# A change to a kernel

A Trainium2 kernel in raw Bass. Each change is traced through the code before it is run; then its result is given, and at the end why.

## The inputs

The reference program's inputs, by name, type and shape:

~~~text
x: float32 [8, 128, 512]
ctx_4096: float32 [8, 128, 512]
mask_BxSxS2_bk0: bool [8, 128, 128]
L0_attn_q_codes: int32 [512, 4096]
L0_attn_q_scales: float32 [4, 4096]
L0_attn_k_codes: int32 [512, 1024]
L0_attn_k_scales: float32 [4, 1024]
L0_attn_v_codes: int32 [512, 1024]
L0_attn_v_scales: float32 [4, 1024]
L0_attn_o_codes: int32 [4096, 512]
L0_attn_o_scales: float32 [32, 512]
L0_xattn_position_bias: float32 [32, 128, 128]
L0_xattn_ln_weight: float32 [512]
L0_xattn_w_q: float32 [4096, 512]
L0_xattn_w_k: float32 [4096, 512]
L0_xattn_w_v: float32 [4096, 512]
L0_xattn_w_out: float32 [512, 4096]
L0_ffn_gate_w: float32 [8, 512]
L0_ffn_lora_A: float32 [8, 64, 512]
L0_ffn_lora_B: float32 [8, 512, 64]
L1_attn_Wq: float32 [512, 512]
L1_attn_Wk: float32 [512, 128]
L1_attn_Wv: float32 [512, 128]
L1_attn_Wo: float32 [512, 512]
L1_xattn_Wq: float32 [512, 4096]
L1_xattn_bq: float32 [4096]
L1_xattn_Wkv: float32 [512, 2048]
L1_xattn_bkv: float32 [2048]
L1_xattn_Wo: float32 [4096, 512]
L1_xattn_bo: float32 [512]
L1_ffn_weight: float32 [512, 512]
L1_ffn_bias: float32 [512]
L1_ffn_lora_A: float32 [3, 16, 512]
L1_ffn_lora_B: float32 [3, 512, 16]
L1_ffn_lora_start_indices: int32 [4]
~~~

## The kernel

This version passes the check below. Parts that the changes do not touch are left out, as marked.

~~~python
import copy
from contextlib import ExitStack
import numpy as np
import concourse.bass as bass
from concourse import mybir
F32 = mybir.dt.float32
F32R = mybir.dt.float32r
I32 = mybir.dt.int32
U8 = mybir.dt.uint8
ALU = mybir.AluOpType
ACT = mybir.ActivationFunctionType
AX = mybir.AxisListType
# ... lines 13 to 18 left out
HALF = 4
TOK = HALF * S
# ... lines 21 to 26 left out
    return pe.matmul(out, stationary(LO), moving(HI), start=False, stop=last, skip_group_check=True)
def wait_count(eng, sem, count):
    if isinstance(count, int) and count <= 0:
        return
    eng.wait_ge(sem, count)
class Semaphores:
    def __init__(self, nc):
        self.nc, self.handles = nc, []
    def new(self, name):
        self.handles.append(self.nc.alloc_semaphore(name=name))
        return self.handles[-1]
    def clear(self):
        self.nc.clear_and_free_semaphores(self.handles)
        self.handles = []
        self.nc.all_engine_barrier()
def as_f32(ap):
    return ap.bitcast(F32)
class Moments:
    def __init__(self, ctx, nc, x):
        self.x = x
        self.stats = ctx.enter_context(nc.sbuf_tensor("moments_stats", [128, B, 6], F32))
        self.mean_var = ctx.enter_context(nc.sbuf_tensor("moments_mean_var", [128, B, 2], F32))
    def begin(self, sems, name):
        self.measured = sems.new(f"{name}_measured")
    def again(self, sems, name):
        other = copy.copy(self)
        other.begin(sems, name + "_again")
        return other
    def measure(self, dve, b, x_added, count):
        dve.wait_ge(x_added, count)
        dve.bn_stats(self.stats[:, b, :], self.x[:, b, :]).then_inc(self.measured, 1)
    def aggregate(self, dve, batches):
        for b in batches:
            dve.wait_ge(self.measured, b + 1)
            last = dve.bn_aggr(self.mean_var[:, b, :], self.stats[:, b, :])
        return last
class Norm:
    def __init__(self, ctx, sems, nc, name, moments, xT, scratch, banks, ident, rms_weight=None, rms_loaded=None):
        self.nc, self.moments, self.x, self.xT, self.scratch, self.banks, self.ident = nc, moments, moments.x, xT, scratch, banks, ident
        self.rms_weight, self.rms_loaded = rms_weight, rms_loaded
        self.factors = 1 if rms_weight is None else 2
        def small(n, shape):
            return ctx.enter_context(nc.sbuf_tensor(f"{name}_{n}", shape, F32))
        def sem(n):
            return sems.new(f"{name}_{n}")
        self.mean_var = moments.mean_var
        self.radicand = small("radicand", [128, self.factors, B])
        self.minus_half = small("minus_half", [128, self.factors, B])
        self.factor = small("factor", [128, self.factors, B])
        if rms_weight is not None:
            self.one_plus = small("one_plus", [128, B])
            self.mean_rstd = small("mean_rstd", [128, B])
            self.update_ready = sem("update_ready")
        self.moments_ready = sem("moments_ready")
        self.var_ready = sem("var_ready")
        self.radicand_ready = sem("radicand_ready") if rms_weight is not None else self.var_ready
        self.half_set = sem("half_set")
        self.factor_ready = sem("factor_ready")
        self.normed = sem("normed")
        self.transposed = sem("transposed")
        self.hi_ready = sem("xt_hi_ready")
        self.ready = sem("xt_ready")
    def statistics(self, dve, x_ready=None):
        for h in range(2):
            if x_ready is not None:
                for b in range(h * HALF, (h + 1) * HALF):
                    self.moments.measure(dve, b, x_ready[b], 16)
                self.moments.aggregate(dve, range(h * HALF, (h + 1) * HALF)).then_inc(self.moments_ready, 1)
                dve.wait_ge(self.moments_ready, h + 1)
            some = slice(h * HALF, (h + 1) * HALF)
            var, var_eps = self.mean_var[:, some, 1], self.radicand[:, 0, some]
            dve.tensor_scalar(var_eps, var, EPS, None, ALU.add).then_inc(self.var_ready, 1)
            if self.rms_weight is not None:
# ... lines 100 to 106 stand in the diff
            if b < B:
                if b % HALF == 0:
                    dve.wait_ge(self.factor_ready, b // HALF + 1)
                if b >= 2:
                    dve.wait_ge(self.transposed, b - 1)
                dve.tensor_scalar(self.scratch[:, b % 2, :], self.x[:, b, :], self.mean_var[:, b, 0:1],
                                  self.factor[:, self.factors - 1, b:b + 1], ALU.subtract, ALU.mult)\
# ... lines 114 to 119 stand in the diff
        dve.wait_ge(self.hi_ready, b + 1)
        if self.rms_weight is None:
            dve.tensor_tensor(self.xT[:, LO, :, tokens], bank, as_f32(self.xT[:, HI, :, tokens]), ALU.subtract)\
               .then_inc(self.ready, 1)
        else:
            for k in range(KT):
                last = dve.scalar_tensor_tensor(self.xT[:, LO, k, tokens], bank[:, k, :],
                                                self.rms_weight[:, k:k + 1],
                                                as_f32(self.xT[:, HI, k, tokens]), ALU.mult, ALU.subtract)
            last.then_inc(self.ready, 1)
    def update_x(self, dve):
        rstd = self.factor[:, 0, :]
        dve.tensor_scalar(self.one_plus[:], rstd, 1.0, None, ALU.add)
        dve.tensor_tensor(self.mean_rstd[:], self.mean_var[:, :, 0], rstd, ALU.mult).then_inc(self.update_ready, 1)
        dve.wait_ge(self.update_ready, 1)
        for b in range(B):
            last = dve.tensor_scalar(self.x[:, b, :], self.x[:, b, :], self.one_plus[:, b:b + 1],
                                     self.mean_rstd[:, b:b + 1], ALU.mult, ALU.subtract)
        last.then_inc(self.update_ready, 1)
        dve.wait_ge(self.update_ready, 2)
    def gpsimd(self, pool):
        pool.memset(self.minus_half[:], -0.5).then_inc(self.half_set, 1)
        pool.wait_ge(self.half_set, 1)
        for h in range(2):
            some = slice(h * HALF, (h + 1) * HALF)
            pool.wait_ge(self.radicand_ready, h + 1)
            pool.tensor_tensor(self.factor[:, :, some], self.radicand[:, :, some], self.minus_half[:, :, some],
                               ALU.pow).then_inc(self.factor_ready, 1)
    def tensor(self, pe, batches=range(B)):
        for b in batches:
            pe.wait_ge(self.normed, b + 1)
            if b >= 2:
                pe.wait_ge(self.ready, b - 1)
            for k in range(KT):
                last = pe.transpose(self.banks[:, b % 2, k * 128:(k + 1) * 128],
                                    self.scratch[:, b % 2, k * 128:(k + 1) * 128], self.ident[:])
            last.then_inc(self.transposed, 1)
    def scalar(self, act, batches=range(B)):
        if self.rms_weight is not None and batches[0] == 0:
            act.wait_ge(self.rms_loaded, 16)
        for b in batches:
            act.wait_ge(self.transposed, b + 1)
            bank = self.banks[:, b % 2, :].rearrange("p (k t) -> p k t", k=KT)
            tokens = slice(b * S, (b + 1) * S)
            if self.rms_weight is None:
                act.activation(self.xT[:, HI, :, tokens], bank, ACT.Copy).then_inc(self.hi_ready, 1)
            else:
                for k in range(KT):
                    last = act.activation(self.xT[:, HI, k, tokens], bank[:, k, :], ACT.Copy,
                                          scale=self.rms_weight[:, k:k + 1])
                last.then_inc(self.hi_ready, 1)
class Plan:
    PER_HALF = 6
    def __init__(self, shared_kv):
        self.shared_kv = shared_kv
        if shared_kv:
            self.heads, self.kv_heads, self.unit_batches = 4, 1, 1
            self.tasks = [("q", 0), ("k", 0), ("q", 1), ("q", 2), ("q", 3), ("v", 0)]
            self.phases = [[0, 1], [2, 3], [4], [5]]
            self.splits = {1: [("q", 0), ("k", 0)], 2: [("q", 1)], 3: [("q", 2)], 4: [("q", 3), ("v", 0)],
                           5: [("o", 0)], 6: [("o", 1), ("o", 2)], 7: [("o", 3)]}
        else:
            self.heads, self.kv_heads, self.unit_batches = 2, 2, 2
            self.tasks = [("q", 0), ("k", 0), ("q", 1), ("k", 1), ("v", 0), ("v", 1)]
            self.phases = [[0, 1, 2], [3, 4, 5]]
            self.splits = {0: [("q", 0), ("k", 0), ("q", 1)], 1: [("k", 1), ("v", 0), ("v", 1)],
                           2: [("o", 0)], 3: [("o", 1)]}
        self.groups = NH // self.heads
        self.half_units = HALF // self.unit_batches
        self.group_units = 2 * self.half_units
        self.units = self.groups * self.group_units
        self.order = [c for j in sorted(self.splits) for c in self.splits[j]]
# ... lines 192 to 210 left out
def each_step(eng, plan, step):
# ... lines 212 to 215 left out
    with eng.Fori(0, plan.groups // 2 - 1) as turn:
        for odd in (1, 0):
            for j in range(plan.group_units):
                step(turn * 2 + (2 - odd), j, False, odd)
# ... lines 220 to 222 left out
def attention(nc, sems, name, plan, moments, ident, weights, source, rope=None, causal=None, pad_mask=None,
              position_bias=None, rms_weight=None, codes=False, out_bias=None,
# ... lines 225 to 229 left out
    with ExitStack() as ctx:
        def sb(n, shape, dt=F32):
            return ctx.enter_context(nc.sbuf_tensor(f"{name}_{n}", shape, dt))
        def pb(n, shape):
            return ctx.enter_context(nc.psum_tensor(f"{name}_{n}", shape, F32))
# ... lines 235 to 244 left out
        def weight(kind, i, part, odd):
            if kind == "o":
                return w_o[:, part, 1 - odd, i, :]
            return {"q": w_q, "k": w_k, "v": w_v}[kind][:, part, i, :]
        staged = sb("staged", [128, P.slots, D + (biases is not None)], I32 if codes else F32)
        qT = sb("qT", [128, 2, 2, H, TOK], F32R)
        kT = sb("kT", [128, 2, 2, NK, TOK], F32R)
        v_tok = sb("v_tok", [128, 2, 2, HALF, NK * HD], F32R)
# ... lines 253 to 266 left out
        norm = Norm(ctx, sems, nc, f"{name}_norm", moments, xT, scratch, out_bank, ident, rms_cols, rms_loaded)
# ... lines 268 to 295 left out
        if codes:
# ... lines 297 to 322 left out
        if source is not None:
            if pad_mask is not None:
                context_ring = vT + [pad_add[:, h * HALF:(h + 1) * HALF, :].rearrange("p b k -> p (b k)")
# ... lines 326 to 343 left out
        def splits_at(g, j, fixed):
            for kind, i in P.splits.get(j, []):
                of = g + 1
                if fixed and not 0 <= of < P.groups:
                    continue
                yield kind, i, P.chunk_number((kind, i), g), P.chunk_slot((kind, i)), of
        def first_splits():
            for j in sorted(P.splits):
                if j < P.first_step:
                    for kind, i in P.splits[j]:
                        yield kind, i, P.chunk_number((kind, i), -1), P.chunk_slot((kind, i)), 0
# ... lines 355 to 376 left out
        def _(sp):
            def load(kind, i, number, slot, of):
# ... lines 379 to 384 left out
                if codes:
# ... lines 386 to 388 left out
            if x_dram is not None:
                for b in range(B):
                    if b == HALF:
# ... lines 392 to 397 left out
            for args in first_splits():
                load(*args)
# ... lines 400 to 418 left out
            def step(g, j, fixed, odd):
                for args in splits_at(g, j, fixed):
                    load(*args)
# ... lines 422 to 427 left out
                if fixed and g < 0 and j == P.first_step and out_bias is not None:
                    sp.wait_ge(norm.transposed, B)
# ... lines 430 to 434 left out
        def _(pe):
            if ident_dram is not None:
                pe.wait_ge(ident_loaded, 16)
            norm.tensor(pe, range(HALF))
            def step(g, j, fixed, odd):
# ... lines 440 to 460 left out
                if unit_there(s - 1, fixed):
# ... lines 462 to 464 left out
                    slot = odd if j > 0 else 1 - odd
                    pairs = P.pairs((j - 1) % UG)
                    for bi in range(BU):
                        number = (s - 1) * BU + bi
                        bank = (j - 1 + bi) % 2 if BU == 1 else bi
                        wait_count(pe, out_added, number - 1)
                        mine = [i for i, (b, h) in enumerate(pairs) if b == pairs[0][0] + bi]
                        for n, i in enumerate(mine):
                            h = pairs[i][1]
                            last = matmul3(pe, out_bank[:, bank, :], lambda p: outT[:, p, i * S:(i + 1) * S],
                                           lambda p: w_o[:, p, slot, h, :], n == 0, n == len(mine) - 1)
                        last.then_inc(out_done, 1)
                if unit_there(s, fixed):
                    wait_count(pe, probsT_ready, s + 1)
                    slot = P.half_of(j)
                    if j % UH == 0:
                        wait_count(pe, task_read, P.PER_HALF * (2 * g + slot + 1))
                    if P.shared_kv:
                        b = P.pairs(j)[0][0]
                        last = matmul3(pe, outT_bank[:], lambda p: v_tok[:, p, slot, b, :],
                                       lambda p: probsT[:, p, :], True, True)
                    else:
                        for i, (b, h) in enumerate(P.pairs(j)):
                            last = matmul3(pe, outT_bank[:, i * S:(i + 1) * S],
                                           lambda p: v_tok[:, p, slot, b, h * HD:(h + 1) * HD],
                                           lambda p: probsT[:, p, i * S:(i + 1) * S], True, True)
                    last.then_inc(attended, 1)
                for kind, i, k, half, number, slot in turns_at(g, j, fixed):
                    wait_count(pe, v_copied, P.kv_heads * half + i + 1)
                    for b in range(HALF):
                        last = pe.transpose(proj_bank[:, P.bank_of(k), b * S:(b + 1) * S],
                                            vT[i][:, b * S:(b + 1) * S], ident[:])
                    last.then_inc(projected, 1)
                for kind, i, k, half, number, slot in tasks_at(g, j, fixed):
                    bank = proj_bank[:, P.bank_of(k), :]
                    wait_count(pe, task_read, number - 2)
                    if slot == 0:
                        of = g + P.target(j)[0] // 2
                        wait_count(pe, chunk_ready, P.chunk_number((kind, i), of - 1) + 1)
                    if fixed and half < 2:
                        if k == 0:
                            pe.wait_ge(norm.ready, HALF * (half + 1))
                        if source is not None and k == 1:
                            pe.wait_ge(context_ready, KT * (half + 1))
                    src, w = {"q": (xT, w_q), "k": (kvT, w_k), "v": (kvT, w_v)}[kind]
                    for kt in range(KT):
                        last = matmul3(pe, bank, lambda p: w[:, p, i, kt * 128:(kt + 1) * 128],
                                       lambda p: src[:, p, kt, slot * TOK:(slot + 1) * TOK], kt == 0, kt == KT - 1)
                    last.then_inc(v_projected if kind == "v" else projected, 1)
                    if fixed and g < 0 and j == P.first_step and k < 2:
                        norm.tensor(pe, range(HALF + 2 * k, HALF + 2 * k + 2))
            each_step(pe, P, step)
        def v_part(part, slot, i):
            return v_tok[:, part, slot, :, i * HD:(i + 1) * HD]
        def v_bank(k):
            return proj_bank[:, P.bank_of(k), :].rearrange("p (b n) -> p b n", n=HD)
        @block.scalar
        def _(act):
            def split_high(args, cycle, odd):
                kind, i, number, slot, of = args
                if kind == "o":
                    wait_count(act, out_done, cycle * UG * BU)
                else:
                    wait_count(act, projected, last_task_use(kind, i, of))
                if codes:
                    wait_count(act, dequantized, number + 1)
                else:
                    act.wait_ge(chunk_loaded[slot], chunk_load_count(kind, i, cycle))
                raw = as_f32(staged[:, slot, 0:D]) if codes else staged[:, slot, 0:D]
                if biases is not None and kind != "o":
                    wait_count(act, task_read, last_task_use(kind, i, of))
                    act.activation(columns[kind][:, i:i + 1], staged[:, slot, D:D + 1], ACT.Copy)
                act.activation(weight(kind, i, HI, odd), raw, ACT.Copy).then_inc(chunk_hi, 1)
            def split_all(chunks, cycle, odd):
                for args in chunks:
                    split_high(args, cycle, odd)
            split_all(list(first_splits()), -1, 1)
            def split_context(h):
                for n in range(h * KT, (h + 1) * KT):
                    raw, (k, tokens) = context_piece(n)
                    act.wait_ge(context_loaded[n], 16)
                    act.activation(kvT[:, HI, k, tokens], raw, ACT.Copy).then_inc(context_hi, 1)
            norm.scalar(act, range(HALF))
            if source is not None:
                split_context(0)
            norm.scalar(act, range(HALF, B))
            def tasks_high(g, j, fixed):
                for kind, i, k, half, number, slot in tasks_at(g, j, fixed):
                    bank = proj_bank[:, P.bank_of(k), :]
                    if kind in "qk":
                        out = (qT if kind == "q" else kT)[:, HI, slot, i, :]
                        if rope is not None:
                            act.wait_ge(rotated, P.qk_per_half * half + qk_place(k) + 1)
                            act.activation(out, direct[:, ring_of(k, slot), :], ACT.Copy)\
                               .then_inc(task_hi, 1)
                            continue
                        act.wait_ge(projected, number + 1)
                        done = task_hi
                    else:
                        out, done = vT[i], v_copied
                        act.wait_ge(v_projected, P.kv_heads * half + i + 1)
                        if pad_mask is not None and fixed and half == 0:
                            act.wait_ge(context_ready, 2 * KT)
                    if biases is not None:
                        act.activation(out, bank, ACT.Identity, bias=columns[kind][:, i:i + 1]).then_inc(done, 1)
                    else:
# ... lines 571 to 576 stand in the diff
                if rope is not None:
                    tasks_high(g - (j == 0), (j - 1) % UG, fixed)
                if unit_there(s + 1, fixed):
                    wait_count(act, bias_ready, s + 2)
                    scores = masked_scores if masked else score_bank[:]
                    for i in range(4):
                        last = act.activation(probs[:, i * S:(i + 1) * S], scores[:, i * S:(i + 1) * S], ACT.Exp,
                                              bias=exp_bias[:, i:i + 1], scale=scale, accum_out=exp_sum[:, i:i + 1])
                    last.then_inc(exped, 1)
                for kind, i, k, half, number, slot in turns_at(g, j, fixed):
                    act.wait_ge(projected, number + 1)
                    act.activation(v_part(HI, slot, i), v_bank(k), ACT.Copy).then_inc(task_hi, 1)
                if unit_there(s, fixed):
                    act.wait_ge(attended, s + 1)
                    wait_count(act, out_done, s * BU)
# ... lines 592 to 598 stand in the diff
        @block.vector
        def _(dve):
            def dequantize(chunks, cycle):
                for kind, i, number, slot, of in chunks:
                    dve.wait_ge(chunk_loaded[slot], chunk_load_count(kind, i, cycle))
# ... lines 604 to 612 stand in the diff
                dve.tensor_reduce(row_any[:], mask_bytes[:], AX.X, ALU.max).then_inc(mask_ready, 1)
                dve.wait_ge(mask_ready, 1)
# ... lines 615 to 620 stand in the diff
                       .then_inc(probsT_ready, 1)
                if unit_there(s + 1, fixed):
                    j1 = (j + 1) % UG
                    pairs = P.pairs(j1)
                    batch = P.half_of(j1) * HALF + pairs[0][0]
                    dve.wait_ge(scored, s + 2)
                    scores = score_bank[:].rearrange("p (i k) -> p i k", i=4)
                    out = masked_scores.rearrange("p (i k) -> p i k", i=4)
                    if causal is not None:
                        dve.tensor_tensor(out, scores, causal_add[:].unsqueeze(1).broadcast_to([128, 4, S]), ALU.add)\
                           .then_inc(biased, 1)
                        dve.wait_ge(biased, s + 2)
                        scores = out
                    if pad_mask is not None:
                        if j1 == 0:
                            dve.wait_ge(head_bias_loaded, 16 * (g + (j + 1) // UG + 1))
                        b4 = [128, BU, H, S]
                        dve.tensor_tensor(out.rearrange("p (b h) k -> p b h k", b=BU),
                                          scores.rearrange("p (b h) k -> p b h k", b=BU),
                                          head_bias[:].unsqueeze(1).broadcast_to(b4), ALU.add).then_inc(biased, 1)
                        wait_count(dve, biased, 2 * s + 3)
                        o4 = out.rearrange("p (b h) k -> p b h k", b=BU)
                        dve.tensor_tensor(o4, o4, pad_add[:, batch:batch + BU, :].unsqueeze(2).broadcast_to(b4),
                                          ALU.add).then_inc(biased, 1)
                        dve.wait_ge(biased, 2 * s + 4)
                        scores = out
                    dve.tensor_reduce(neg_max[:], scores, AX.X, ALU.max, negate=True).then_inc(row_max, 1)
                    if scale != 1.0:
                        dve.wait_ge(row_max, s + 2)
                        dve.tensor_scalar(exp_bias[:], neg_max[:], scale, None, ALU.mult).then_inc(bias_ready, 1)
                if unit_there(s - 1, fixed):
                    first = P.half_of((j - 1) % UG) * HALF + P.pairs((j - 1) % UG)[0][0]
                    for bi in range(BU):
                        bank = (j - 1 + bi) % 2 if BU == 1 else bi
                        dve.wait_ge(out_done, (s - 1) * BU + bi + 1)
                        xb = x[:, first + bi, :]
                        dve.tensor_tensor(xb, out_bank[:, bank, :], xb, ALU.add).then_inc(out_added, 1)
# ... lines 658 to 664 stand in the diff
                    dve.reciprocal(inv_sum[:], exp_sum[:]).then_inc(summed, 1)
                    if pad_mask is not None:
                        dve.wait_ge(summed, s + 2)
                        inv2 = inv_sum[:].rearrange("p (b h) -> p b h", b=BU)
                        dve.tensor_tensor(inv2, inv2, row_any[:, batch:batch + BU].unsqueeze(2)
                                          .broadcast_to([128, BU, H]), ALU.mult).then_inc(inv_ready, 1)
                    wait_count(dve, inv_ready, s + 2)
                    dve_probs = probs.rearrange("p (i k) -> p i k", i=4)
                    dve.tensor_tensor(dve_probs, dve_probs, inv_sum[:].unsqueeze(2).broadcast_to([128, 4, S]),
                                      ALU.mult).then_inc(probs_ready, 1)
                for kind, i, k, half, number, slot in turns_at(g, j, fixed):
                    dve.wait_ge(task_hi, number + 1)
                    dve.tensor_tensor(v_part(LO, slot, i), v_bank(k), as_f32(v_part(HI, slot, i)),
                                      ALU.subtract).then_inc(task_read, 1)
                if unit_there(s, fixed):
                    dve.wait_ge(outT_hi, s + 1)
                    dve.tensor_tensor(outT[:, LO, :], outT_bank[:], as_f32(outT[:, HI, :]), ALU.subtract)\
                       .then_inc(outT_ready, 1)
                for kind, i, k, half, number, slot in tasks_at(g, j, fixed):
                    bank = proj_bank[:, P.bank_of(k), :]
                    if kind in "qk" and rope is not None:
                        ring = ring_of(k, slot)
                        wait_count(dve, qk_ready, P.qk_per_half * half + qk_place(k) - 1)
                        dve.wait_ge(projected, number + 1)
                        def four(ap):
                            return ap.rearrange("p (b t) -> p b t", b=HALF)
                        for a, z, out in ((0, 128, direct), (64, 128, crossed), (0, 64, crossed)):
                            to = (a, z) if out is direct else ((a + 64) % 128, (a + 64) % 128 + 64)
                            table = cosine if out is direct else sine
                            last = dve.tensor_tensor(four(out[to[0]:to[1], ring, :]), four(bank[a:z]),
                                                     table[a:z, :].unsqueeze(1).broadcast_to([z - a, HALF, S]),
                                                     ALU.mult)
                        last.then_inc(task_read, 1)
                        continue
                    if kind == "v":
                        continue
                    dve.wait_ge(task_hi, number + 1)
                    out = qT if kind == "q" else kT
                    if biases is not None:
                        dve.scalar_tensor_tensor(out[:, LO, slot, i, :], bank, columns[kind][:, i:i + 1],
                                                 as_f32(out[:, HI, slot, i, :]), ALU.add, ALU.subtract)\
                           .then_inc(task_read, 1)
                    else:
                        dve.tensor_tensor(out[:, LO, slot, i, :], bank, as_f32(out[:, HI, slot, i, :]),
                                          ALU.subtract).then_inc(task_read, 1)
                if fixed and g < 0 and j == P.first_step and rms_weight is not None:
                    norm.update_x(dve)
                if fixed and g < 0 and j == P.first_step + 1 and pad_mask is not None:
                    set_up_mask()
                if fixed and g < 0 and j < P.first_step + 2 and out_bias is not None:
                    h = j - P.first_step
                    dve.wait_ge(out_bias_loaded, 16)
                    for b in range(h * HALF, (h + 1) * HALF):
                        last = dve.tensor_tensor(x[:, b, :], x[:, b, :], bias_o, ALU.add)
                    last.then_inc(out_biased, 1)
                    dve.wait_ge(out_biased, h + 1)
            each_step(dve, P, step)
            next_moments.aggregate(dve, range(B))
        @block.gpsimd
        def _(pool):
            def split_low(args, odd):
                kind, i, number, slot, of = args
                raw = as_f32(staged[:, slot, 0:D]) if codes else staged[:, slot, 0:D]
                wait_count(pool, chunk_hi, number + 1)
                pool.tensor_tensor(weight(kind, i, LO, odd), raw, as_f32(weight(kind, i, HI, odd)), ALU.subtract).then_inc(chunk_ready, 1)
            norm.gpsimd(pool)
            for args in first_splits():
                split_low(args, 1)
            def split_context(h):
                for n in range(h * KT, (h + 1) * KT):
                    raw, (k, tokens) = context_piece(n)
                    pool.wait_ge(context_hi, n + 1)
                    pool.tensor_tensor(kvT[:, LO, k, tokens], raw, as_f32(kvT[:, HI, k, tokens]),
                                       ALU.subtract).then_inc(context_ready, 1)
            if source is not None:
                split_context(0)
            def rotate_low(g, j, fixed):
                for kind, i, k, half, number, slot in tasks_at(g, j, fixed):
                    if kind in "qk":
                        out = qT if kind == "q" else kT
# ... lines 745 to 751 stand in the diff
                        if kind in "qk":
                            ring = ring_of(k, slot)
# ... lines 754 to 761 stand in the diff
class Splitter:
    def __init__(self, sems, nc, name):
        self.pieces = []
        self.high_done = sems.new(f"{name}_weight_hi")
        self.ready = sems.new(f"{name}_weight_ready")
    def add(self, loaded, count, raw, high, low):
        self.pieces.append((loaded, count, raw, high, low))
    def scalar(self, act, first=0, end=None):
        for loaded, count, raw, high, _ in self.pieces[first:end]:
            act.wait_ge(loaded, count)
            act.activation(high, raw, ACT.Copy).then_inc(self.high_done, 1)
    def gpsimd(self, pool, first=0, end=None):
        for n, (_, _, raw, high, low) in list(enumerate(self.pieces))[first:end]:
            pool.wait_ge(self.high_done, n + 1)
            pool.tensor_tensor(low, raw, as_f32(high), ALU.subtract).then_inc(self.ready, 1)
def expert_layer(nc, sems, moments, ident, gate_w, lora_a, lora_b):
    name, E, x = "moe", 8, moments.x
    with ExitStack() as ctx:
        def sb(n, shape, dt=F32):
            return ctx.enter_context(nc.sbuf_tensor(f"{name}_{n}", shape, dt))
        def pb(n, shape):
            return ctx.enter_context(nc.psum_tensor(f"{name}_{n}", shape, F32))
        def sem(n):
            return sems.new(f"{name}_{n}")
        xT = sb("xT", [128, 2, KT, B * S], F32R)
        scratch = sb("scratch", [128, 2, D])
        gate_raw, gate = sb("gate_raw", [128, KT, E]), sb("gate", [128, 2, KT, E], F32R)
        a_raw, a = sb("a_raw", [128, KT, D]), sb("a", [128, 2, KT, D], F32R)
        b_raw, b_w = sb("b_raw", [128, KT, D]), sb("b_w", [128, 2, KT, D], F32R)
        rank_first = sb("rank_first", [128, B, E])
        shifted, prob = sb("shifted", [128, B, E]), sb("prob", [128, B, E])
        equal, key, rest = sb("equal", [128, B, E]), sb("key", [128, B, E]), sb("rest", [128, B, E])
        chosen = [sb("chosen0", [128, B, E]), sb("chosen1", [128, B, E])]
        expert_weight = sb("expert_weight", [128, B, E])
        best = [sb("best0", [128, B]), sb("best1", [128, B])]
        top, total, inverse, best_key = (sb(n, [128, B]) for n in ("top", "total", "inverse", "best_key"))
        gateT = sb("gateT", [E, B * S])
        hidden_raw = sb("hidden_raw", [128, B, D])
        hidden = sb("hidden", [128, 2, D])
        hiddenT = sb("hiddenT", [128, 2, 2, D], F32R)
        norm_bank = pb("norm_bank", [128, 2, 512])
        gate_bank = pb("gate_bank", [128, 512])
        hidden_bank = pb("hidden_bank", [128, 2, 512])
        hiddenT_bank = pb("hiddenT_bank", [128, 512])
        y_bank = pb("y_bank", [128, 2, 512])
        norm = Norm(ctx, sems, nc, f"{name}_norm", moments, xT, scratch, norm_bank, ident)
        split = Splitter(sems, nc, name)
        loaded = [sem(f"loaded{i}") for i in range(3)]
        split.add(loaded[0], 16, gate_raw[:], gate[:, HI], gate[:, LO])
        for k in range(KT):
            split.add(loaded[1], 16, a_raw[:, k, :], a[:, HI, k, :], a[:, LO, k, :])
        for k in range(KT):
            split.add(loaded[2], 16, b_raw[:, k, :], b_w[:, HI, k, :], b_w[:, LO, k, :])
        rank_set, gated, exped, small, weighted_ready = (sem(n) for n in (
            "rank_set", "gated", "exped", "small", "weighted_ready"))
        gateT_done, gateT_copied, hidden_copied = sem("gateT_done"), sem("gateT_copied"), sem("hidden_copied")
        hidden_done, hidden_scaled, hidden_transposed = sem("hidden_done"), sem("hidden_scaled"), sem("hiddenT_done")
        hiddenT_hi, hiddenT_ready, y_done, y_added = (sem(n) for n in ("hiddenT_hi", "hiddenT_ready", "y_done", "y_added"))
        shifted_ready = sem("shifted_ready")
        moments.begin(sems, name)
        block = ctx.enter_context(nc.Block())
        @block.sync
        def _(sp):
            sp.dma_start(gate_raw[:], gate_w).then_inc(loaded[0], 16)
            sp.dma_start(a_raw[:], lora_a).then_inc(loaded[1], 16)
            sp.dma_start(b_raw[:], lora_b).then_inc(loaded[2], 16)
        @block.gpsimd
        def _(pool):
            pool.iota(rank_first[:], pattern=[[0, B], [-1, E]], base=E, channel_multiplier=0,
                      allow_small_or_imprecise_dtypes=True).then_inc(rank_set, 1)
            norm.gpsimd(pool)
            split.gpsimd(pool)
        @block.scalar
        def _(act):
            split.scalar(act, 0, 1)
            for h in range(2):
                norm.scalar(act, range(h * HALF, (h + 1) * HALF))
# ... lines 839 to 854 left out
        def _(pe):
            for h in range(2):
                norm.tensor(pe, range(h * HALF, (h + 1) * HALF))
                pe.wait_ge(split.ready, 1)
                pe.wait_ge(norm.ready, HALF * (h + 1))
# ... lines 860 to 896 left out
        def _(dve):
            norm.statistics(dve)
            norm.vector(dve)
# ... lines 900 to 953 left out
def adapter_layer(nc, sems, moments, ident, weight, bias, lora_a, lora_b, starts, out):
    name, N, R, x = "ffn", 3, 16, moments.x
    with ExitStack() as ctx:
        def sb(n, shape, dt=F32):
            return ctx.enter_context(nc.sbuf_tensor(f"{name}_{n}", shape, dt))
        def pb(n, shape):
            return ctx.enter_context(nc.psum_tensor(f"{name}_{n}", shape, F32))
# ... lines 961 to 982 left out
        norm = Norm(ctx, sems, nc, f"{name}_norm", moments, xT, scratch, norm_bank, ident)
# ... lines 984 to 1005 left out
        def _(pool):
# ... lines 1007 to 1010 left out
            norm.gpsimd(pool)
            split.gpsimd(pool)
        @block.scalar
        def _(act):
            split.scalar(act, 0, 1)
            norm.scalar(act, range(HALF))
            split.scalar(act, 1)
            norm.scalar(act, range(HALF, B))
# ... lines 1019 to 1024 left out
        def _(pe):
            norm.tensor(pe, range(HALF))
            pe.wait_ge(split.ready, 1)
            pe.wait_ge(norm.ready, HALF)
# ... lines 1029 to 1035 left out
            norm.tensor(pe, range(HALF, HALF + 2))
            down(1)
            norm.tensor(pe, range(HALF + 2, B))
            pe.wait_ge(small_loaded, 48)
            pe.wait_ge(split.ready, 1 + KT)
            pe.wait_ge(norm.ready, B)
# ... lines 1042 to 1058 left out
        def _(dve):
            norm.statistics(dve)
            norm.vector(dve)
# ... lines 1062 to 1090 left out
def small_attention(nc, sems, moments, ident, w_q_dram, w_k_dram, w_v_dram, w_o_dram, rope_q, rope_k, causal, parities, swap_dram):
# ... lines 1092 to 1096 left out
    with ExitStack() as ctx:
        def sb(n, shape, dt=F32):
            return ctx.enter_context(nc.sbuf_tensor(f"{name}_{n}", shape, dt))
        def pb(n, shape):
            return ctx.enter_context(nc.psum_tensor(f"{name}_{n}", shape, F32))
# ... lines 1102 to 1128 left out
        norm = Norm(ctx, sems, nc, f"{name}_norm", moments, xT, scratch, proj_bank, ident)
# ... lines 1130 to 1176 left out
        def _(pe):
            for h in range(2):
                norm.tensor(pe, range(h * HALF, (h + 1) * HALF))
                pe.wait_ge(split.ready, N_KV)
                pe.wait_ge(norm.ready, HALF * (h + 1))
# ... lines 1182 to 1186 left out
            for n in range(len(tasks) + 1):
# ... lines 1188 to 1202 left out
                if n == 1:
                    pe.wait_ge(vT_copied, 2)
                    for b in range(B):
                        last = pe.transpose(out_bank[:, b // HALF, (b % HALF) * 128:(b % HALF + 1) * 128],
                                            vT[:, b // HALF, (b % HALF) * S:(b % HALF + 1) * S], ident[:])
# ... lines 1208 to 1254 left out
        def _(act):
            split.scalar(act, 0, N_KV)
            norm.scalar(act)
# ... lines 1258 to 1267 left out
            for n, (kind, t, h) in enumerate(tasks):
# ... lines 1269 to 1278 left out
                if n == 1:
# ... lines 1280 to 1283 left out
                    for i in range(2):
                        for par in range(2):
                            last = act.activation(heads(v_tok[:, i * HALF:(i + 1) * HALF, par, :])[:, :, :, par, :],
                                                  heads(out_bank[:, i, :].rearrange("p (b n) -> p b n", b=HALF))
# ... lines 1288 to 1314 left out
        def _(dve):
            norm.statistics(dve)
            norm.vector(dve)
            dve.wait_ge(const_loaded, 16 * 7)
            def four(ap):
                return ap.rearrange("p (b t) -> p b t", b=HALF)
            def table(ap):
                return ap[:].unsqueeze(1).broadcast_to([128, HALF, S])
# ... lines 1323 to 1377 left out
        def _(pool):
            norm.gpsimd(pool)
# ... lines 1380 to 1392 left out
def decoder(nc, a, out):
    with ExitStack() as ctx:
        x = ctx.enter_context(nc.sbuf_tensor("x_stream", [128, B, D], F32))
        ident = ctx.enter_context(nc.sbuf_tensor("ident", [128, 128], F32))
        moments = Moments(ctx, nc, x)
        sems = Semaphores(nc)
        attention(nc, sems, "a0", Plan(shared_kv=True), moments, ident,
                  {"q": a["q0"], "k": a["k0"], "v": a["v0"], "o": a["o0"], "q_scales": a["q0_scales"],
                   "k_scales": a["k0_scales"], "v_scales": a["v0_scales"], "o_scales": a["o0_scales"]},
                  None, rope=(a["cos0"], a["sin0"]), causal=a["causal"], codes=True, scale=HD ** -0.5,
# ... lines 1403 to 1499 left out
~~~

## The check

Each version is built for the chip and then run in the instruction-level simulator with its race detector on. The run must end, and the outputs must be finite and agree with the reference within bounds. A version can fail by a data race, a semaphore race, a deadlock, NaN or inf, wrong values, a read of memory that it has not written, or a refusal by the build. The simulator fills memory that was never written with NaN and refuses most reads of bytes that still belong to an earlier tile.

## Change 1, to the kernel above

~~~diff
--- before.py
+++ after.py
@@ -100,7 +100,7 @@
                 dve.wait_ge(self.var_ready, h + 1)
                 dve.scalar_tensor_tensor(self.radicand[:, 1, some], var_eps, EPS, var, ALU.mult, ALU.add)\
                    .then_inc(self.radicand_ready, 1)
-    def vector(self, dve):
+    def vector(self, dve, after_batch=lambda b: None):
         if self.rms_weight is not None:
             dve.wait_ge(self.rms_loaded, 16)
         for b in range(B + 1):
@@ -114,6 +114,7 @@
                    .then_inc(self.normed, 1)
             if b >= 1:
                 self.vector_low(dve, b - 1)
+            after_batch(b)
     def vector_low(self, dve, b):
         bank = self.banks[:, b % 2, :].rearrange("p (k t) -> p k t", k=KT)
         tokens = slice(b * S, (b + 1) * S)
@@ -571,6 +572,9 @@
                         act.activation(out, bank, ACT.Copy).then_inc(done, 1)
             def step(g, j, fixed, odd):
                 s = g * UG + j
+                before = fixed and g < 0
+                if before:
+                    split_all(list(splits_at(g, j, fixed)), g, odd)
                 if unit_there(s, fixed):
                     act.wait_ge(probs_transposed, s + 1)
                     act.activation(probsT[:, HI, :], probsT_bank[:], ACT.Copy).then_inc(probsT_hi, 1)
@@ -592,7 +596,8 @@
                     act.activation(outT[:, HI, :], outT_bank[:], ACT.Copy).then_inc(outT_hi, 1)
                 if rope is None:
                     tasks_high(g, j, fixed)
-                split_all(list(splits_at(g, j, fixed)), g, odd)
+                if not before:
+                    split_all(list(splits_at(g, j, fixed)), g, odd)
                 if late_context(g, j, fixed):
                     split_context(1)
             each_step(act, P, step)
@@ -604,9 +609,7 @@
                     dve.scalar_tensor_tensor(as_f32(staged[:, slot, :]), staged[:, slot, :], 8.0, scales[:, slot, :],
                                               ALU.subtract, ALU.mult).then_inc(dequantized, 1)
             norm.statistics(dve, x_loaded)
-            if codes:
-                dequantize(list(first_splits()), -1)
-            norm.vector(dve)
+            norm.vector(dve, lambda b: dequantize(list(first_splits())[b - 1:b] if codes and b >= 1 else [], -1))
             def set_up_mask():
                 dve.wait_ge(context_ready, 2 * KT)
                 dve.tensor_scalar(pad_add[:], mask_bytes[:], 1.0, -MASKED, ALU.subtract, ALU.mult)
@@ -615,6 +618,9 @@
             wait_count(dve, const_loaded, 16 * n_consts)
             def step(g, j, fixed, odd):
                 s = g * UG + j
+                before = fixed and g < 0
+                if codes and before:
+                    dequantize(list(splits_at(g, j, fixed)), g)
                 if unit_there(s, fixed):
                     dve.wait_ge(probsT_hi, s + 1)
                     dve.tensor_tensor(probsT[:, LO, :], probsT_bank[:], as_f32(probsT[:, HI, :]), ALU.subtract)\
@@ -658,7 +664,7 @@
                     if fixed and s - 1 >= (P.groups - 1) * UG:
                         for bi in range(BU):
                             next_moments.measure(dve, first + bi, out_added, (s - 1) * BU + bi + 1)
-                if codes:
+                if codes and not before:
                     dequantize(list(splits_at(g, j, fixed)), g)
                 if unit_there(s + 1, fixed):
                     dve.wait_ge(exped, s + 2)
@@ -745,7 +751,13 @@
                         pool.wait_ge(task_hi, number + 1)
                         pool.tensor_tensor(out[:, LO, slot, i, :], direct[:, ring_of(k, slot), :],
                                            as_f32(out[:, HI, slot, i, :]), ALU.subtract).then_inc(qk_ready, 1)
+            def split_chunks(g, j, fixed, odd):
+                for args in splits_at(g, j, fixed):
+                    split_low(args, odd)
             def step(g, j, fixed, odd):
+                before = fixed and g < 0
+                if before:
+                    split_chunks(g, j, fixed, odd)
                 if rope is not None:
                     rotate_low(g - (j == 0), (j - 1) % UG, fixed)
                     for kind, i, k, half, number, slot in tasks_at(g, j, fixed):
@@ -754,8 +766,8 @@
                             pool.wait_ge(task_read, number + 1)
                             pool.tensor_tensor(direct[:, ring, :], direct[:, ring, :], crossed[:, ring, :], ALU.add)\
                                 .then_inc(rotated, 1)
-                for args in splits_at(g, j, fixed):
-                    split_low(args, odd)
+                if not before:
+                    split_chunks(g, j, fixed, odd)
                 if late_context(g, j, fixed):
                     split_context(1)
             each_step(pool, P, step)
~~~

### Trace

**Step 1. The diff, hunk by hunk.**
- Hunks 1 and 2: `Norm.vector` gains `after_batch`, called at the end of every trip b = 0..B, after `vector_low(dve, b - 1)`.
- Hunk 3 (scalar `step`): for `fixed and g < 0`, `split_all` runs at the head of the step. It touches `staged`, the weight HI parts and `chunk_hi`.
- Hunk 4: the old `split_all` place at the tail is kept for the other steps.
- Hunk 5: on vector, `dequantize(list(first_splits()), -1)` before `norm.vector` is removed. It is replaced by a lambda that dequantizes chunk b - 1 on trip b. It touches `staged`, `dequantized` and `chunk_loaded`.
- Hunks 6 and 7: vector `dequantize` in a step moves to the head for `g < 0`.
- Hunks 8 and 9: gpsimd wraps the `split_low` loop in `split_chunks`, and moves it to the head for `g < 0`. It touches the weight LO parts and `chunk_ready`.

**Step 2. The default callback.** `after_batch=lambda b: None` serves the callers `norm.vector(dve)` in the expert, adapter and small attention layers. It issues nothing there, so those streams are unchanged. An attention call without `codes` passes a lambda that yields an empty list, so `dequantize([], -1)` also issues nothing. Only layers with `codes=True` see hunk 5, and the first one built, `"a0"`, is such a layer.

**Step 3. How many first chunks, and does the slice cover them?** For `Plan(shared_kv=True)`, `unit_batches` is 1, `half_units` is 4 and `group_units` is 8. The definition of `first_step` is left out. The tensor engine waits `task_read` for `PER_HALF * (2 * g + slot + 1)` before unit j = 0 of a group, so the six tasks of half 0 must come in the preceding group's steps. There are four phases, which points to steps 4 to 7 and `first_step` 4.

`first_splits` takes j < `first_step` from `splits`: j = 1 gives q0 and k0, j = 2 gives q1, j = 3 gives q2, so four chunks. The slice `[b - 1:b]` gives chunk 0 on trip 1, chunk 1 on trip 2, chunk 2 on trip 3 and chunk 3 on trip 4. Trips 5 to 8 give an empty slice. Coverage is complete, with up to eight chunks possible. The exact count does not matter below, as long as there is at least one.

**Step 4. Is the new order on vector compatible with the order on scalar?** The vector stream for `"a0"` after `norm.statistics(dve, x_loaded)` now is:
- trip b = 0: wait `factor_ready` 1, write `scratch[:, 0, :]`, `normed` becomes 1; `after_batch(0)` does nothing;
- trip b = 1: write `scratch[:, 1, :]`, `normed` becomes 2; then `vector_low(dve, 0)`, which begins with `dve.wait_ge(self.hi_ready, b + 1)`, that is `hi_ready` >= 1; only after that `after_batch(1)` issues the first `dequantize`.

Who raises `hi_ready`? Its only increments are in `Norm.scalar`, by `.then_inc(self.hi_ready, 1)`. In the attention's scalar block the printed order is:
- `split_all(list(first_splits()), -1, 1)`;
- the definition of `split_context`;
- `norm.scalar(act, range(HALF))`.

So the first `hi_ready` increment stands behind every first chunk's `split_high` in the scalar stream.

**Step 5. What does `split_high` wait for with codes?** The line is `if codes: wait_count(act, dequantized, number + 1)`. Could that wait vanish because the count is not positive? `wait_count` drops only counts <= 0. The body of `chunk_number` is left out. It is used with group -1 for these chunks, and both `wait_count(pool, chunk_hi, number + 1)` and the tensor engine's `chunk_ready` wait on `chunk_number(..., of - 1) + 1` treat the number as a zero-based index. The first chunk therefore has number 0, and the wait is `dequantized` >= 1. Were it negative, the passing version would read `staged` with nothing ordering it after the dequantize that writes it, so the numbering must start at 0.

The earlier waits in `split_high`, on `projected` use counts for the first group, have no bearing on this.

**Step 6. Close the ring by values.** At the stop:
- Scalar sits at `dequantized` >= 1, with `dequantized` = 0.
- Vector sits in trip 1 at `hi_ready` >= 1, with `hi_ready` = 0.
- `dequantized` is raised only by `.then_inc(dequantized, 1)` in `dequantize` on vector; its first instance is behind the `hi_ready` wait.
- `hi_ready` is raised only by scalar, behind the `dequantized` wait.

Could a queue slip past its own wait? The Trainium skill's architecture page says that each engine has its own instruction stream and that engines synchronise only through semaphores; the PSUM page says that the scalar and vector queues are strict FIFO. No later instruction can overtake the wait. The removed block `if codes: dequantize(list(first_splits()), -1)` was what filled `dequantized` before the first `hi_ready` wait, and nothing took its place ahead of that wait.

**Step 7. Does anything else escape the ring?** The tensor engine finishes the transposes of batches 0 and 1, since `normed` reaches 2, and `transposed` becomes 2. For b = 2 it waits on `normed` 3, which vector never gives. Gpsimd computes both factor halves and then waits in `split_low` on `chunk_hi` 1. Sync may finish its loads, but raises neither semaphore. Every compute engine is left waiting, for any data and any schedule.

**Step 8. The moved step work, briefly.** For g = -1, scalar and gpsimd split at the head of a step, in the same order of chunks, so `chunk_hi` and `chunk_ready` keep their numbering. Vector dequantizes at the head too, ahead of the scalar split of the same step. The split in a step, or with codes vector's dequantize ahead of it, waits on `chunk_loaded`, filled by sync's `load`, whose body is left out. The destinations and operands are those of the old calls, so no operand becomes illegal. No unit of group -1 exists, so nothing in the attention part is displaced. Whatever these hunks do, they lie behind the stop of step 6 in `"a0"`.

**Step 9. Ranking.** No race or unwritten read precedes the stop on the printed lines: `staged` is not read before its dequantize, because the scalar wait holds. The `hi_ready` / `dequantized` cycle is certain on every schedule and comes in the first layer's preamble. The one unseen premise is that `first_splits()` is not empty, which the task placement supports strongly. The forecast is a deadlock.

Verdict before the run: it deadlocks (chance of passing: 3 in 100).

### Result

The version deadlocked.

~~~text
DeadlockException: Deadlock detected!
simulate(): machine quiescent with 37 timeline(s) still parked — deadlock:
  core 0 I-2378: parked on SemWait { wait: SyncWait { sync_type: semaphore, id: 145, ant_name: Some("a0_dequantized"), wait_mode: sem_ge_imm, wait_value: Some(1), wait_reg: None }, receive_overhead_ns: 8 }
  core 0 I-3193: parked on SemWait { wait: SyncWait { sync_type: semaphore, id: 106, ant_name: Some("a0_norm_xt_hi_ready"), wait_mode: sem_ge_imm, wait_value: Some(1), wait_reg: None }, receive_overhead_ns: 7 }
[cut]
~~~

## Trying a fix

Step 6 found this ring. In the message `a0_dequantized` >= 1 belongs to I-2378, the scalar split, and `a0_norm_xt_hi_ready` >= 1 to I-3193, vector's `vector_low(dve, 0)`; the rest is cut. With codes, scalar must raise `hi_ready` to 4 before its first splits; vector's new interleaving then stays.

~~~diff
--- before.py
+++ after.py
@@ -540,5 +540,6 @@
                 for args in chunks:
                     split_high(args, cycle, odd)
-            split_all(list(first_splits()), -1, 1)
+            if not codes:
+                split_all(list(first_splits()), -1, 1)
             def split_context(h):
                 for n in range(h * KT, (h + 1) * KT):
@@ -547,4 +548,6 @@
                     act.activation(kvT[:, HI, k, tokens], raw, ACT.Copy).then_inc(context_hi, 1)
             norm.scalar(act, range(HALF))
+            if codes:
+                split_all(list(first_splits()), -1, 1)
             if source is not None:
                 split_context(0)
~~~

Scalar now gives `hi_ready` 1 to 4 without a dequantized chunk, so vector reaches trips 1 to 4 and supplies the likely four chunks. The tensor engine can then run task 0 and transpose batches 4 and 5. More than four first chunks would close a new ring, as would an identity or RMS load queued behind a full staging slot. Both rest on left-out lines and look unlikely; layers without codes keep their scalar order. Chance of passing: 85 in 100.

The patched version passed the check.

The cause and cure stand on the simulator's pass; the patched version was not run on a chip. "Scalar must raise `hi_ready` to 4" is too strong: 1 releases trip 1 and its chunk, and the split of the nth chunk needs only n. "The likely four chunks" guessed at left-out lines; the printed order points to three. With codes, the patch places scalar's first splits after its first four batches of the norm and adds no wait. Restoring the early `dequantize` would also cure, but take back hunk 5.

## Why change 1 failed

An in-order engine cannot reach an increment that stands behind its own unmet wait. That comes from the code plus the Trainium skill's PSUM page: scalar and vector queues are strict FIFO. Before the change, `dequantize(list(first_splits()), -1)` ahead of `norm.vector(dve)` protected scalar's order of splits before the norm. A chip would hang too (not run).

The trace in hindsight. The forecast was right, by the real cause; steps 4 to 6 decided it.

Step 3 is false on the count: "so four chunks" and "`first_step` 4" were guessed from left-out lines. On the tensor engine the turns of v stand before the tasks in a step, so v needs a later step for its turn. The `task_read` wait of the next group's j = 0 stands before the turns too, so the turn comes by step 7 and the v task by step 6. With one phase a step, as step 3 assumes, the four phases point to steps 3 to 6 and `first_step` 3: q0, k0, q1. The ring needs only one chunk.

Step 8 is false where it says "nothing in the attention part is displaced". At g = -1, j = 7, s + 1 = 0 is the first unit, so its row maximum and `ACT.Exp` now follow the moved work. The patched version keeps that order and passed.

The result settles step 5's doubt: the wait value is 1. Step 8's `load` body stays unseen.

To carry over. When work that raises a semaphore is moved behind another wait on an in-order engine, check that the increments which that wait needs do not stand, in their own engine's stream or through further engines, behind a wait that only the moved increments can meet. A wait whose count is already reached by then closes no ring.
